# A change to a kernel

A Trainium2 kernel in raw Bass. Each change is traced through the code before it is run; then its result is given, and at the end why.

## The inputs

From the reference program:

~~~python
kernel_name = 'mk_adaln_attn_ffn_d2_seqx_r4_0cb072'
~~~

The reference program's inputs, by name, type and shape:

~~~text
x: float32 [8, 512, 256]
condB_tauraws: float32 [8]
cond_256: float32 [8, 64]
condB_bn2: float32 [8]
cond_1024: float32 [8, 256]
itok_B_0_7: int32 [8]
itok_B_0_6: int32 [8]
L0_cond_tau_ctx: float32 []
L0_cond_Wg: float32 [256, 512]
L0_cond_bg: float32 [256]
L0_cond_Wn1: float32 [64, 256]
L0_cond_bn1: float32 [64]
L0_cond_Wsoma: float32 [256, 256]
L0_cond_bsoma: float32 [256]
L0_cond_Wtemp: float32 [256, 256]
L0_cond_btemp: float32 [256]
L0_cond_Wout: float32 [256, 256]
L0_cond_gamma: float32 [256]
L0_cond_beta: float32 [256]
L0_attn_W_in: float32 [1024, 256]
L0_attn_conv_w: float32 [512, 1, 4]
L0_attn_conv_b: float32 [512]
L0_attn_W_x: float32 [96, 512]
L0_attn_W_dt: float32 [512, 64]
L0_attn_b_dt: float32 [512]
L0_attn_A_raw: float32 [16, 512]
L0_attn_D: float32 [512]
L0_attn_W_out: float32 [256, 512]
L0_cond2_weight: float32 [8, 256, 256]
L0_cond2_bias: float32 [8, 256]
L0_ffn_Wg: float32 [256, 8]
L0_ffn_bg: float32 [8]
L0_ffn_W1: float32 [8, 256, 512]
L0_ffn_b1: float32 [8, 512]
L0_ffn_W2: float32 [8, 512, 256]
L0_ffn_b2: float32 [8, 256]
L1_cond_wi: float32 [1024, 256]
L1_cond_wo: float32 [256, 1024]
L1_cond_common_wi_a: float32 [16, 256]
L1_cond_common_wi_b: float32 [1024, 16]
L1_cond_common_wo_a: float32 [16, 1024]
L1_cond_common_wo_b: float32 [256, 16]
L1_cond_experts_wi_a: float32 [8, 16, 256]
L1_cond_experts_wi_b: float32 [8, 1024, 16]
L1_cond_experts_wo_a: float32 [8, 16, 1024]
L1_cond_experts_wo_b: float32 [8, 256, 16]
L1_attn_Wq: float32 [512, 256]
L1_attn_Wk: float32 [512, 256]
L1_attn_Wv: float32 [2048, 256]
L1_cond2_down_w: float32 [8, 256, 128]
L1_cond2_down_b: float32 [8, 128]
L1_cond2_up_w: float32 [8, 128, 256]
L1_cond2_up_b: float32 [8, 256]
L1_cond2_ln_g: float32 [8, 256]
L1_cond2_ln_b: float32 [8, 256]
L1_ffn_Wg: float32 [256, 32]
L1_ffn_W1: float32 [32, 256, 128]
L1_ffn_W2: float32 [32, 128, 256]
L1_ffn_W3: float32 [32, 256, 128]
L1_ffn_Ws1: float32 [256, 256]
L1_ffn_Ws2: float32 [256, 256]
L1_ffn_Ws3: float32 [256, 256]
~~~

## The kernel

This version passes the check below. Parts that the changes do not touch are left out, as marked.

~~~python
from contextlib import ExitStack
import numpy as np
import concourse.bass as bass
from concourse import mybir
F32 = mybir.dt.float32
BF16 = mybir.dt.bfloat16
I32 = mybir.dt.int32
ALU = mybir.AluOpType
ACT = mybir.ActivationFunctionType
X = mybir.AxisListType.X
P = 128
B = 8
T = 512
TT = T // P
D = 256
# ... lines 16 to 27 left out
NH, RH = 8, 64
# ... lines 29 to 31 left out
N = B * T
CAP = 4 * (B * T * K1) // E1
# ... lines 34 to 36 left out
GR = 4
# ... lines 38 to 43 left out
        self.E, self.K = experts, chosen
# ... lines 45 to 52 left out
M1 = Mixture(E1, K1, CAP)
class Tensors:
    pass
class Chain:
    def __init__(self, eng, sem):
        self.eng, self.sem, self.n = eng, sem, 0
    def step(self, ins):
        ins.then_inc(self.sem, 1)
        self.n += 1
    def all_but(self, k):
        if self.n > k:
            self.eng.wait_ge(self.sem, self.n - k)
    def link(self, ins):
        self.step(ins)
        self.eng.wait_ge(self.sem, self.n)
def build(nc, a, out):
    with ExitStack() as ctx:
# ... lines 70 to 74 left out
        def sem(name, scope=ctx):
            s = scope.enter_context(nc.semaphore(name))
            sems.append(s)
            return s
# ... lines 79 to 89 left out
        tile_no = sb("tile_no", [P, -(-M1.tiles // P)])
# ... lines 91 to 98 left out
        tab_e = sb("tab_e", [1, M1.tiles], I32)
        tab_z = sb("tab_z", [1, M1.tiles], I32)
# ... lines 101 to 103 left out
        for M, n in ((M0, "0"), (M1, "1")):
            M.sorted = dram("sorted" + n, [M.places, ROW])
            M.slots = dram("slots" + n, [P * M.tiles + N * M.K + P * TT * M.K, D])
            M.pairs = M.slots[P * M.tiles:, :]
            M.weight = dram("weight" + n, [B + 1, P, TT * M.K])
        x1d = dram("x1d", [B, P, DC, T])
        modd = dram("modd", [NTR, T])
        bcd = dram("bcd", [2, 2 * NS, T])
        resd = dram("resd", [B, P, TT, D])
# ... lines 113 to 117 left out
        with ExitStack() as st:
            with nc.Block() as block:
                @block.gpsimd
                def _(pool):
                    pool.memset(zeros[:], 0.0).then_inc(masks, 1)
                    for t, v in ((epst, EPS), (ones, 1.0), (mean, 1.0 / D), (ident, 0.0), (tri, 1.0), (carry, 0.0)):
                        pool.memset(t[:], v).then_inc(masks, 1)
                    pool.wait_ge(masks, 7)
                    pool.affine_select(out=ident[:, :], in_=ident[:, :], compare_op=ALU.not_equal, fill=1.0,
                                       base=0, pattern=[[-1, P]], channel_multiplier=1).then_inc(masks, 1)
                    pool.affine_select(out=tri[:, :], in_=tri[:, :], compare_op=ALU.is_ge, fill=0.0,
                                       base=0, pattern=[[1, P]], channel_multiplier=-1).then_inc(masks, 1)
                    pairs = dict(pattern=[[K1, TT], [1, K1]], channel_multiplier=TT * K1)
                    small = dict(allow_small_or_imprecise_dtypes=True)
                    pool.iota(off[:, 0:E0], pattern=[[M0.region, E0]], base=-1, channel_multiplier=0, **small).then_inc(masks, 1)
                    pool.iota(off[:, E0:], pattern=[[M1.region, E1]], base=-1, channel_multiplier=0, **small).then_inc(masks, 1)
                    pool.iota(steps[:, :], pattern=[[P, N // P]], base=0, channel_multiplier=0, **small).then_inc(masks, 1)
                    pool.iota(tile_no[:, :], pattern=[[P, -(-M1.tiles // P)]], base=0, channel_multiplier=1, **small).then_inc(masks, 1)
                    pool.iota(own[:, :, :], base=0, **pairs, **small).then_inc(masks, 1)
                    number_slots(pool, M0).then_inc(masks, 1)
                @block.sync
                def _(sp):
                    sp.wait_ge(masks, 1)
                    for M in (M0, M1):
                        sp.dma_start(M.sorted[M.spare:M.spare + P, :], zeros[:, :]).then_inc(scratch, 16)
                    for q in range(TT * K0):
                        sp.dma_start(M0.pairs[N * K0 + P * q:N * K0 + P * (q + 1), :], zeros[:, 0:D]).then_inc(scratch, 16)
                    sp.dma_start(M0.weight[B], zeros[:, 0:TT * K0]).then_inc(scratch, 16)
                    sp.wait_ge(scratch, (3 + TT * K0) * 16)
        def load_first(st):
# ... lines 148 to 181 left out
            with nc.Block() as block:
                @block.sync
                def _(sp):
                    for t, name in loads:
                        sp.dma_start(t if isinstance(t, bass.AP) else t[:], a[name]).then_inc(ld, 16)
                    sp.dma_start(tau[:, 0:NTR], a["tau"].partition_broadcast(P)).then_inc(ld, 16)
                    sp.dma_start(tau[:, NTR:NTR + 1], a["tau_ctx"].partition_broadcast(P)).then_inc(ld, 16)
                    sp.dma_start(bn2[:, :], a["bn2"].rearrange("(d o) -> d o", o=1)).then_inc(ld, 16)
                    sp.dma_start(bg0[:, :], a["bg0"].partition_broadcast(P)).then_inc(ld, 16)
                    sp.wait_ge(ld, 16 * (len(loads) + 4))
                @block.scalar
                def _(act):
                    act.wait_ge(ld, 16 * (len(loads) + 4))
                    act.wait_ge(exps, 1)
                    act.activation(alpha[:, :], tau[:, :], ACT.Exp).then_inc(exps, 1)
                    act.activation(An[:, :, :], An[:, :, :], ACT.Exp).then_inc(exps, 1)
                    act.wait_ge(exps, 4)
                    act.activation(blend[:, :, :], blend[:, :, :], ACT.Exp).then_inc(exps, 1)
                @block.vector
                def _(dve):
# ... lines 202 to 204 left out
                    ch.step(dve.tensor_copy(ones_b[:, :], ones[:, :]))
                    ch.step(dve.tensor_copy(tri_b[:, :], tri[:, :]))
                    for j in range(JI):
                        for s in range(4):
                            ch.step(dve.tensor_scalar(Dc[:, j, s, :], ident[:, :], cw[:, j, s:s + 1], None, ALU.mult))
                        k = 5 * DC + 1 + 2 * JI + j
                        ch.step(dve.tensor_scalar(Dg[:, j, :], ident[:, :], vec[:, k:k + 1], None, ALU.mult))
# ... lines 212 to 227 left out
                    for j in range(DC):
                        for d in range(NTR):
                            ch.step(dve.tensor_scalar(mix[:, j, d, :], ident[:, :], blend[:, j, d:d + 1], None, ALU.mult))
            return (Wg, Wn1, Wn2, Wsoma, Wtemp, WoutC, Win, Wxd, Wxbc, Wdt, Wo, Wg0, bg0, vec, cw, An, alpha, bn2,
                    mix, Dg, Dc, h1, dts)
        def load_second(st):
# ... lines 234 to 245 left out
            with nc.Block() as block:
                @block.gpsimd
                def _(pool):
                    pool.memset(carry[:], 0.0).then_inc(clear, 1)
                    number_slots(pool, M1).then_inc(clear, 1)
                @block.sync
                def _(sp):
                    for t, name in ((wi, "wi"), (wo, "wo"), (Wg1, "Wg1"),
                                    (Wq, "Wq"), (Wk, "Wk"), (Wv, "Wv"), (Wsh, "Wsh")):
                        sp.dma_start(t if isinstance(t, bass.AP) else t[:], a[name]).then_inc(ld, 16)
            return wi, wo, Lr, Wg1, Wq, Wk, Wv, Wsh, ld
        for M, n in ((M0, "first"), (M1, "second")):
# ... lines 258 to 274 left out
        stage = ctx.enter_context(ExitStack())
# ... lines 276 to 304 left out
        def product(pe, dst, pairs, done=None):
            for i, (lhsT, rhs) in enumerate(pairs):
                last = pe.matmul(dst, lhsT, rhs, start=(i == 0), stop=(i == len(pairs) - 1))
            if done is not None:
                last.then_inc(done, 1)
        def choose(dve, ch, gate_exp, logits, probs, tmp, srt, small, E, K, k=0):
# ... lines 311 to 318 left out
            for t in range(TT):
                ch.step(dve.max(srt[:, t, :], probs[:, t, :]))
            ch.all_but(0)
# ... lines 322 to 325 left out
            for t in range(TT):
                ch.step(dve.tensor_tensor_scan(tmp[:, 2, t, :], tmp[:, 1, t, :], tmp[:, 1, t, :], 0.0,
                                               ALU.add, ALU.max))
            ch.all_but(0)
# ... lines 330 to 363 left out
        def route_tensors(M, st, R):
# ... lines 365 to 375 left out
            v.pw = sb("pw", [P, TT, K], scope=st)
# ... lines 377 to 389 left out
        def count_choices(pe, M, v, bank, k=0):
# ... lines 391 to 399 left out
        def select(dve, ch, M, v, bank, bias=None, k=0):
# ... lines 401 to 416 left out
        def place_pairs(dve, ch, M, v, bank, limit=False, k=0):
            E, K = M.E, M.K
            base = off[:, 0:E0] if M is M0 else off[:, E0:]
            pb, wgt, tmp, srt, small, pl, pw = v.pb, v.wgt, v.tmp, v.srt, v.small, v.pl, v.pw
# ... lines 421 to 424 left out
            ch.step(dve.tensor_tensor(carry[:, 0:E], carry[:, 0:E], ps[:, bank, TT * E:(TT + 1) * E], ALU.add))
# ... lines 426 to 433 left out
            for t in range(TT):
                ch.step(dve.max(srt[:, t, :], tmp[:, 1, t, :]))
            ch.all_but(0)
            ch.link(dve.tensor_scalar(pl[:, :, :], srt[:, :, 0:K], -1.0, float(M.none), ALU.mult, ALU.add))
            dve.tensor_copy(new_slot[:, :, :], slot[:, :, :]).then_inc(r_pl, 1)
            ch.link(dve.scalar_tensor_tensor(out=pw[:, :, :], in0=pl[:, :, :], scalar=float(M.none),
                                             in1=own[:, :, 0:K], op0=ALU.is_equal, op1=ALU.mult))
            dve.tensor_tensor(new_pl[:, :, 0:K], pl[:, :, :], pw[:, :, :], ALU.add).then_inc(r_pl, 1)
            dve.wait_ge(r_pl, (2 + K) * k + 1)
            ch.step(dve.tensor_scalar(slot[:, :, :], slot[:, :, :], float(T * K), None, ALU.add))
            for i in range(K):
# ... lines 445 to 447 left out
                dve.tensor_reduce(pw[:, :, i], tmp[:, 2], X, ALU.add).then_inc(r_pl, 1)
                dve.wait_ge(r_pl, (2 + K) * k + i + 3)
        def store_weights(sp, b, M, v, k=0):
            sp.wait_ge(r_pl, (2 + M.K) * (k + 1))
            sp.dma_start(M.weight[b], v.pw[:, :, :].rearrange("p t k -> p (t k)")).then_inc(r_out, 16)
        def second_tensors(st):
            v = route_tensors(M1, st, K1)
# ... lines 455 to 462 left out
        def second_pe(pe, v, part):
            if part == 0:
                route_logits(pe, M1, 7, ya, Wg1)
# ... lines 466 to 476 left out
            elif part == 4:
                pe.wait_ge(h_hh, ES)
                count_choices(pe, M1, v, 7)
# ... lines 480 to 499 left out
        def second_dve(dve, v):
            ch = Chain(dve, r_st)
            select(dve, ch, M1, v, 7)
            second_hidden(dve, v)
            place_pairs(dve, ch, M1, v, 7, limit=True)
# ... lines 505 to 515 left out
        def second_store(sp, b, v):
            store_weights(sp, b, M1, v)
            sp.wait_ge(h_acc, 2)
            sp.dma_start(resd[b], v.res[:, :, :]).then_inc(r_out, 16)
            sp.wait_ge(r_out, 32)
        def route_second_last(b, loads):
            with ExitStack() as st:
                v = second_tensors(st)
                m = table_tensors(M1, st)
                with nc.Block() as block:
                    @block.gpsimd
                    def _(pool):
                        send_rows(pool, M1, v)
                        pool.wait_ge(M1.listed, 16 * TT * K1 * (b + 1))
                    @block.tensor
                    def _(pe):
                        second_pe(pe, v, 0)
                        count_choices(pe, M1, v, 2)
                        second_pe(pe, v, 1)
                        turn_table(pe, m)
                        second_pe(pe, v, 2)
                        second_pe(pe, v, 3)
                        pe.wait_ge(h_hh, ES)
                        second_pe(pe, v, 5)
                    @block.scalar
                    def _(act):
                        second_act(act, v, 0)
                        second_act(act, v, 1)
                        pad_regions(act, M1, E1 // 2, E1 // 2)
                        second_act(act, v, 2)
                        second_act(act, v, 3)
                    @block.vector
                    def _(dve):
                        ch = Chain(dve, r_st)
                        select(dve, ch, M1, v, 7)
                        place_pairs(dve, ch, M1, v, 2, limit=True)
                        tile_table(dve, M1, m)
                        second_hidden(dve, v)
                        second_sum(dve, v)
                    @block.sync
                    def _(sp):
                        pad_regions(sp, M1, 0, E1 // 2)
                        second_store(sp, b, v)
                        sp.wait_ge(M1.padded, 16 * E1)
                        sp.wait_ge(M1.loaded, 16 * len(loads))
# ... lines 561 to 593 left out
        def route_dve(dve, n, v, ch, k=0):
# ... lines 595 to 622 left out
        def cond_pe(pe, n, c, k):
# ... lines 624 to 647 left out
            elif n in (3, 4, 5, 6):
                for d in (2 * (n - 3), 2 * (n - 3) + 1):
# ... lines 650 to 652 left out
                    for j in range(DC):
                        ins = pe.matmul(ps[:, 6 + j, :], mix[:, j, d, :], c.tr[:, d % 2, j, :],
                                        start=(d == 0), stop=(d == NTR - 1))
                    ins.then_inc(c_sum, 1)
# ... lines 657 to 699 left out
        def cond_dve(dve, n, c, ch, k):
# ... lines 701 to 705 left out
            elif n in (3, 4, 5, 6):
                if n == 3:
                    dve.wait_ge(c_wg, DC * (k + 1))
                    ch.step(dve.tensor_tensor(c.gated[:, :, :], x[:, :, :], c.wg[:, :, :], ALU.mult))
                for d in (2 * (n - 3), 2 * (n - 3) + 1):
                    dve.wait_ge(c_mb[d % 4], 32 * k + 16 * (d // 4 + 1))
                    ch.all_but(0)
# ... lines 713 to 719 left out
                    for j in range(DC):
                        ins = dve.tensor_tensor_scan(c.tr[:, d % 2, j, :], alpha[:, d:d + 1].to_broadcast([P, T]),
                                                     c.gm[:, j, :], 0.0, ALU.mult, ALU.add)
                        if j < DC - 1:
                            ch.step(ins)
                    ins.then_inc(c_tr, 1)
# ... lines 726 to 730 left out
            elif n == 8:
                dve.wait_ge(c_std, k + 1)
                ch.link(dve.reciprocal(c.rstd, c.std))
                for j in range(DC):
                    ch.step(dve.scalar_tensor_tensor(out=y[:, j, :], in0=c.oc[:, j, :], scalar=gamma[:, j:j + 1],
                                                     in1=c.rstd, op0=ALU.mult, op1=ALU.mult))
                for j in range(DC):
                    ch.all_but(0 if j else 1)
# ... lines 739 to 750 left out
        def ahead_pe(pe, n, m, k):
# ... lines 752 to 757 left out
            elif n in (9, 10):
                for j in (2 * (n - 9), 2 * (n - 9) + 1):
                    pe.wait_ge(m_tap, JI * k + j + 1)
                    for s in range(4):
                        ins = pe.matmul(ps[:, 4 + j, s:T], Dc[:, j, 3 - s, :], m.xs[:, j, 0:T - s],
                                        start=(s == 0), stop=(s == 3))
                    ins.then_inc(m_conv, 1)
# ... lines 765 to 882 left out
        def route_last(b, loads):
            M = M0
            with ExitStack() as st:
# ... lines 886 to 888 left out
                with nc.Block() as block:
                    @block.sync
                    def _(sp):
                        sp.dma_start(x1d[b], xm[:, :, :]).then_inc(r_out, 16)
                        load_experts(sp, M, loads)
                        sp.wait_ge(r_out, 32)
                        sp.wait_ge(M.padded, 16 * M.E)
                        sp.wait_ge(M.loaded, 16 * len(loads))
                    @block.gpsimd
                    def _(pool):
                        send_rows(pool, M, v)
                        pool.wait_ge(M.listed, 16 * TT * M.K * (b + 1))
                    @block.tensor
                    def _(pe):
                        for n in range(9):
                            route_pe(pe, n, v)
                        turn_table(pe, m)
                    @block.scalar
                    def _(act):
                        for n in range(9):
                            route_act(act, n, v)
                        pad_regions(act, M, 0, M.E)
                        store_weights(act, b, M, v)
                    @block.vector
                    def _(dve):
                        rt = Chain(dve, r_st)
                        for n in range(9):
                            route_dve(dve, n, v, rt)
                        rt.all_but(0)
                        tile_table(dve, M, m)
        def mixers(m):
            v, c = m.v, m.c
            last = NS * B
            def behind(b):
                return b - 1 if 1 <= b < B else None
            def next_up(b):
                return b + 1 if b + 1 < B else None
            with nc.Block() as block:
                @block.sync
                def _(sp):
# ... lines 929 to 952 left out
                    for b in range(B):
                        k, kc = behind(b), next_up(b)
                        for n in range(NS):
                            N = NS * b + n
# ... lines 957 to 964 left out
                            if n == 10 and b + 2 < B:
# ... lines 966 to 978 left out
                            sp.dma_start(M1.pairs[P * N:P * (N + 1), :], zeros[:, 0:D]).then_inc(z_slots, 16)
                            if n == 13 and kc is not None:
                                store_rows_bc(sp, c, kc)
                    load_subject(B - 1)
                    sp.wait_ge(f_w, 16 * B)
                    sp.wait_ge(z_slots, 16 * last)
                @block.gpsimd
                def _(pool):
                    pool.memset(m.dA[:, :, :, 0:1], 0.0).then_inc(s_cut, 1)
                    for k in range(B - 1):
                        send_rows_in_turn(pool, M0, v, k)
                        pool.wait_ge(M0.listed, 16 * TT * M0.K * (k + 1))
                @block.tensor
                def _(pe):
                    def add_state(N):
                        pe.wait_ge(s_pd, N + 1)
                        for j in range(JI):
                            ins = pe.matmul(ps[:, j, :], ident[:, :], m.hs[:, N % 3, j, :], start=False,
                                            stop=(N % NS == NS - 1))
                        ins.then_inc(s_acc, 1)
# ... lines 999 to 1014 left out
                    for b in range(B):
# ... lines 1016 to 1037 left out
                    pe.wait_ge(s_y, JI * B)
                    out_product()
                @block.scalar
                def _(act):
# ... lines 1042 to 1055 left out
                    for b in range(B):
# ... lines 1057 to 1072 left out
                def _(dve):
# ... lines 1074 to 1110 left out
                    for b in range(B):
                        k, kc = behind(b), next_up(b)
                        for n in range(NS):
                            N = NS * b + n
# ... lines 1115 to 1132 left out
                    gate(B - 1)
                    add_out(B - 1)
        def experts(M, wu, wd, biases=None):
# ... lines 1136 to 1138 left out
            with ExitStack() as st:
# ... lines 1140 to 1178 left out
                with nc.Block() as block:
                    @block.sync
                    def _(sp):
                        def load_rows(t, r, s, row):
                            reuse(sp, e_tx, t - 3)
                            reuse(sp, e_id, t - 3)
                            sp.dma_start(xg[:, s, :], M.sorted[bass.ds(row, P), :]).then_inc(M.gathered[s], 16)
                        pipeline(sp, 0, reader(sp, tab_z, M.spare), (0, load_rows))
                        for s in range(4):
                            sp.wait_ge(M.stored[s], 16 * (NT // 4))
                    @block.gpsimd
                    def _(pool):
                        def keep_slots(t):
                            pool.wait_ge(M.gathered[t % 4], 16 * (t // 4 + 1))
                            pool.tensor_scalar(idt[:, t:t + 1], xg[:, t % 4, D:D + 1], spare[:, t:t + 1], None, ALU.max).then_inc(e_id, 1)
                        def scatter(t):
                            pool.wait_ge(e_id, t + 1)
                            pool.wait_ge(e_od, t + 1)
                            pool.indirect_dma_start(M.slots, bass.IndirectOffsetOnAxis(idt[:, t:t + 1], 0),
                                                    og[:, t % 4, :], None).then_inc(M.stored[t % 4], 16)
                        pool.iota(spare[:, :], pattern=[[P, NT]], base=0, channel_multiplier=1,
                                  allow_small_or_imprecise_dtypes=True).then_inc(e_sp, 1)
                        pool.wait_ge(e_sp, 1)
                        for t in range(AHEAD):
                            keep_slots(t)
                        for t in range(NT):
                            scatter(t)
                            if t + AHEAD < NT:
                                keep_slots(t + AHEAD)
                    @block.tensor
                    def _(pe):
                        def turn_rows(t, r, s, _):
                            pe.wait_ge(M.gathered[s], r * 16 + 16)
                            reuse(pe, e_cx, t - 1)
                            for j in range(DC):
                                ins = pe.transpose(ps[:, s % 2, j * P:(j + 1) * P], xg[:, s, j * P:(j + 1) * P], ident[:, :])
                            ins.then_inc(e_tx, 1)
# ... lines 1216 to 1220 left out
                        def turn_hidden(t, r, s, _):
                            pe.wait_ge(e_hid, t + 1)
                            reuse(pe, e_ch, t - 1)
                            for j in range(JK):
                                ins = pe.transpose(ps[:, 4 + s % 2, j * P:(j + 1) * P], hd[:, s % 2, j * P:(j + 1) * P],
                                                   ident[:, :])
                            ins.then_inc(e_th, 1)
# ... lines 1228 to 1232 left out
                        pipeline(pe, 4, reader(pe, tab_e, E - 1), (0, turn_rows), (1, up), (3, turn_hidden), (4, down))
                    @block.scalar
                    def _(act):
                        def copy_rows(t, r, s, _):
                            act.wait_ge(e_tx, t + 1)
                            reuse(act, e_up, t - 1)
                            act.activation(xT[:, s % 2, :], ps[:, s % 2, 0:D], ACT.Copy).then_inc(e_cx, 1)
                        def silu(t, r, s, _):
                            act.wait_ge(e_up, t + 1)
                            reuse(act, e_hid, t - 1)
                            act.activation(pre[:, s % 2, 0:H1], ps[:, 2 + s % 2, 0:H1], ACT.Silu).then_inc(e_act, 1)
                        def gelu(t, r, s, _):
                            act.wait_ge(e_pre, t + 1)
                            reuse(act, e_th, t - 1)
                            act.activation(hd[:, s % 2, :], pre[:, s % 2, :], ACT.Gelu).then_inc(e_hid, 1)
                        def copy_hidden(t, r, s, _):
                            act.wait_ge(e_th, t + 1)
                            reuse(act, e_dn, t - 1)
                            act.activation(hT[:, s % 2, :], ps[:, 4 + s % 2, 0:JK * P], ACT.Copy).then_inc(e_ch, 1)
                        pipeline(act, 3, None, (0, copy_rows), (1, silu if gated else gelu), (3, copy_hidden))
                    @block.vector
                    def _(dve):
                        def gate(t, r, s, _):
                            dve.wait_ge(e_act, t + 1)
                            reuse(dve, e_th, t - 1)
                            dve.tensor_tensor(hd[:, s % 2, :], pre[:, s % 2, 0:H1], ps[:, 2 + s % 2, H1:2 * H1],
                                              ALU.mult).then_inc(e_hid, 1)
                        def add_bias(t, r, s, e):
                            dve.wait_ge(e_up, t + 1)
                            reuse(dve, e_hid, t - 1)
                            dve.tensor_tensor(pre[:, s % 2, :], ps[:, 2 + s % 2, 0:width], biases[0][:, e, :],
                                              ALU.add).then_inc(e_pre, 1)
                        def finish(t, r, s, e):
                            dve.wait_ge(e_dn, t + 1)
                            reuse(dve, M.stored[s], r * 16)
                            if gated:
                                ins = dve.tensor_copy(og[:, s, :], ps[:, 6 + s % 2, 0:D])
                            else:
                                ins = dve.tensor_tensor(og[:, s, :], ps[:, 6 + s % 2, 0:D], biases[1][:, e, :], ALU.add)
                            ins.then_inc(e_od, 1)
                        pipeline(dve, 4, None if gated else reader(dve, tab_e, E - 1), (1, gate if gated else add_bias), (4, finish))
        def fetch_first(sp, b):
            for t in range(TT):
                sp.dma_start(rg[:, t, :], M0.pairs.rearrange("(b t p k) d -> b t p (k d)", t=TT, p=P, k=K0)[b, t]
# ... lines 1277 to 1283 stand in the diff
                acc = sb("qacc", [P, GR, TT, D], scope=st)
# ... lines 1285 to 1337 stand in the diff
            v.yy = sb("ayy", [P, DC, T], scope=st)
            v.yc = sb("ayc", [P, DC, T], scope=st)
            v.sq = sb("asq", [P, DC, T], scope=st)
            v.sd = sb("asd", [P, T], scope=st)
            v.rstd = sb("arstd", [P, T], scope=st)
            return v
        def adapter_pe(pe, v, part):
            if part == 0:
                product(pe, ps[:, 5, :], [(wa[:, k * P:(k + 1) * P], xa[:, k, :]) for k in range(DC)], d_z)
            elif part == 1:
                pe.wait_ge(d_za, 1)
                for j in range(DC):
                    product(pe, ps[:, 6 - j, :], [(wa[:, DC * P + j * P:DC * P + (j + 1) * P], v.z[:, :])], d_u)
            elif part == 2:
                pe.wait_ge(d_y, DC)
                product(pe, ps[:, 7, :], [(mean[:, :], v.yy[:, k, :]) for k in range(DC)], d_mn)
            else:
                pe.wait_ge(d_sq, DC)
                product(pe, ps[:, 6, :], [(mean[:, :], v.sq[:, k, :]) for k in range(DC)], d_var)
        def adapter_act(act, v, part):
            vec2 = wa[:, DC * P + D:]
            if part == 0:
                act.wait_ge(d_z, 1)
                act.activation(v.z[:, :], ps[:, 5, :], ACT.Relu, bias=vec2[:, 0:1]).then_inc(d_za, 1)
            elif part == 1:
                for j in range(DC):
                    act.wait_ge(d_yc, j + 1)
                    act.activation(v.sq[:, j, :], v.yc[:, j, :], ACT.Square).then_inc(d_sq, 1)
            else:
                act.wait_ge(d_var, 1)
                act.activation(v.sd[:, :], ps[:, 6, :], ACT.Sqrt, bias=epst[:, :]).then_inc(d_sd, 1)
        def adapter_sum(dve, v):
            bu = wa[:, DC * P + D + 1:DC * P + D + 3]
            for j in range(DC):
                dve.wait_ge(d_u, j + 1)
                dve.scalar_tensor_tensor(out=v.yy[:, j, :], in0=ps[:, 6 - j, :], scalar=bu[:, j:j + 1],
                                         in1=xa[:, j, :], op0=ALU.add, op1=ALU.add).then_inc(d_y, 1)
            dve.wait_ge(d_mn, 1)
            for j in range(DC):
                dve.wait_ge(d_y, j + 1)
                dve.tensor_tensor(v.yc[:, j, :], v.yy[:, j, :], ps[:, 7, :], ALU.subtract).then_inc(d_yc, 1)
        def adapter_norm(dve, v):
            ch = Chain(dve, d_st)
            lng, lnb = wa[:, DC * P + D + 3:DC * P + D + 5], wa[:, DC * P + D + 5:]
# ... lines 1382 to 1384 left out
            for j in range(DC):
                ch.step(dve.scalar_tensor_tensor(out=ya[:, j, :], in0=v.yc[:, j, :], scalar=lng[:, j:j + 1],
                                                 in1=v.rstd[:, :], op0=ALU.mult, op1=ALU.mult))
            for j in range(DC):
                ch.all_but(1)
                ch.step(dve.tensor_scalar(ya[:, j, :], ya[:, j, :], lnb[:, j:j + 1], None, ALU.add))
        def adapter_last(loads):
            with ExitStack() as st:
                v = adapter_tensors(st)
                with nc.Block() as block:
                    @block.sync
                    def _(sp):
                        load_experts(sp, M1, loads)
                    @block.tensor
                    def _(pe):
                        for part in range(4):
                            adapter_pe(pe, v, part)
                    @block.scalar
                    def _(act):
                        for part in range(3):
                            adapter_act(act, v, part)
                    @block.vector
                    def _(dve):
                        adapter_sum(dve, v)
                        adapter_norm(dve, v)
# ... lines 1410 to 1415 left out
        def combine_and_feed(b, before):
            M = M0
            with ExitStack() as st:
                acc = sb("qacc", [P, TT, D], scope=st)
# ... lines 1420 to 1426 left out
                with nc.Block() as block:
                    @block.sync
                    def _(sp):
                        sp.dma_start(x[:, :, :], x1d[b]).then_inc(q_ld, 16)
                    @block.tensor
                    def _(pe):
                        for i in range(4):
                            q = slice(2 * R * i, 2 * R * (i + 1))
# ... lines 1435 to 1437 left out
                        for t in range(TT):
                            pe.wait_ge(q_acc, t + 1)
                            for j in range(DC):
                                pe.transpose(ps[:, j, t * P:(t + 1) * P], acc[:, t, j * P:(j + 1) * P],
# ... lines 1442 to 1446 left out
                        for f in range(JF):
# ... lines 1448 to 1453 left out
                            if f == 2:
                                if before is not None:
                                    pe.wait_ge(d_y, DC)
                                for h in range(2):
                                    for i in range(4):
                                        q = slice(2 * R * i, 2 * R * (i + 1))
# ... lines 1460 to 1465 left out
                        for k in range(JF):
                            pe.wait_ge(l_r, k + 1)
                            for j in range(DC):
                                ins = pe.matmul(ps[:, 6 + j, :], woe[:, k, j * P:(j + 1) * P], hid[:, k, :],
                                                start=(k == 0), stop=(k == JF - 1))
                        ins.then_inc(l_o, 1)
                    @block.scalar
                    def _(act):
                        if before is not None:
                            adapter_act(act, v, 0)
                        for f in range(JF):
                            act.wait_ge(l_h, f + 1)
                            act.activation(hid[:, f, :], ps[:, 1 + f % 2, :], ACT.Relu).then_inc(l_r, 1)
                            if before is not None and f in (2, 5):
                                adapter_act(act, v, 1 + f // 4)
                        act.wait_ge(l_o, 1)
                        for j in range(DC):
                            act.activation(y[:, j, :], ps[:, 6 + j, :], ACT.Copy).then_inc(l_oc, 1)
                    @block.vector
                    def _(dve):
                        ch = Chain(dve, q_st)
                        for t in range(TT):
# ... lines 1488 to 1490 left out
                            ch.link(dve.tensor_scalar(acc[:, t, :], rg[:, t, 0:D], pw[:, 2 * t:2 * t + 1], None, ALU.mult))
                            dve.scalar_tensor_tensor(out=acc[:, t, :], in0=rg[:, t, D:2 * D],
                                                     scalar=pw[:, 2 * t + 1:2 * t + 2],
                                                     in1=acc[:, t, :], op0=ALU.mult, op1=ALU.add).then_inc(q_acc, 1)
# ... lines 1495 to 1500 left out
                        dve.wait_ge(q_ld, 16)
# ... lines 1502 to 1515 left out
        def attention(b, before):
            NPJ = NH + 4 * TT
            with ExitStack() as st:
                Q = sb("Q", [P, NH // 2, T], scope=st)
                Kt = sb("Kt", [P, NH // 2, T], scope=st)
                V = sb("V", [P, TT, NH * D], scope=st)
# ... lines 1522 to 1532 left out
                with nc.Block() as block:
                    @block.gpsimd
                    def _(pool):
                        if before is not None:
                            send_rows(pool, M1, v)
                            pool.wait_ge(M1.listed, b * (16 * TT * K1))
                    @block.sync
                    def _(sp):
                        sp.dma_start(ids[0:1, 1:2], a["profile"][b]).then_inc(d_id, 16)
                        sp.wait_ge(d_id, 16)
                        profile = sp.value_load(ids[0:1, 1:2], min_val=0, max_val=7)
                        sp.dma_start(wa[:, :], a["Wad"][profile]).then_inc(d_w, 16)
                        load_lora(sp, b + 1)
                        fetch_first(sp, b + 1)
                        if before is not None:
                            second_store(sp, before, v)
                        sp.wait_ge(d_w, 16)
                    @block.tensor
                    def _(pe):
                        def project(i):
# ... lines 1553 to 1559 left out
                            if i < NH:
                                W, j = (Wq, i) if i < NH // 2 else (Wk, i - NH // 2)
                                pairs = [(W[:, k, j * P:(j + 1) * P], y[:, k, :]) for k in range(DC)]
                            else:
                                t, n = (i - NH) // 4, (i - NH) % 4
                                pairs = [(y[:, k, t * P:(t + 1) * P], Wv[:, k, n * 512:(n + 1) * 512])
                                         for k in range(DC)]
                            product(pe, ps[:, bank_of(i), :], pairs, a_pj)
                        def scores(u):
# ... lines 1569 to 1573 left out
                            for tt in range(2):
                                t = 2 * q + tt
                                for hh in range(2):
                                    o = RH * hh
                                    ins = pe.matmul(ps[:, 2 * hh + tt, :], Q[o:o + RH, i, t * P:(t + 1) * P],
                                                    Kt[o:o + RH, i, :], start=True, stop=True)
                            ins.then_inc(p_s, 1)
                        def turn(u, m):
# ... lines 1582 to 1587 left out
                            for s in range(4):
                                ins = pe.transpose(ps[:, 4 + m % 2, s * P:(s + 1) * P],
                                                   pp[:, u % 2, s, m * P:(m + 1) * P], ident[:, :])
                            ins.then_inc(p_tp, 1)
                        def values(h):
# ... lines 1593 to 1597 left out
                            for j in range(DC):
                                for m in range(TT):
                                    ins = pe.matmul(ps[:, 6 + j, :], V[:, m, h * D + j * P:h * D + (j + 1) * P],
                                                    pT[:, i % 2, h % 2, m, :], start=(h == 0 and m == 0),
                                                    stop=(h == NH - 1 and m == TT - 1))
                            ins.then_inc(p_pv, 1)
# ... lines 1604 to 1678 left out
                    def _(dve):
# ... lines 1680 to 1703 left out
                        maxima(0)
                        normalise(0)
                        for u in range(NH):
                            if u + 1 < NH:
                                maxima(u + 1)
                            turned(u, 1)
                            if u + 1 < NH:
                                normalise(u + 1)
                            turned(u, 3)
                        dve.wait_ge(p_pv, NH)
                        for j in range(DC):
                            ch.step(dve.tensor_tensor(xa[:, j, :], x[:, j, :], ps[:, 6 + j, :], ALU.add))
        def clear_semaphores():
            nums = sorted(s.num for s in sems[first_sem:])
            heads = [n for n in nums if n - 1 not in nums]
            tails = [n for n in nums if n + 1 not in nums]
            with nc.Block() as block:
                @block.sync
                def _(sp):
                    for head, tail in zip(heads, tails):
                        sp.sem_clear(range(head, tail + 1))
        with ExitStack() as st:
            ws = sb("ws", [P, DC * D + DC], scope=st)
            xm = sb("xm", [P, DC, T], scope=st)
            (Wg, Wn1, Wn2, Wsoma, Wtemp, WoutC, Win, Wxd, Wxbc, Wdt, Wo, Wg0, bg0, vec, cw, An, alpha, bn2,
             mix, Dg, Dc, h1, dts) = load_first(st)
            bg, bsoma, btemp, gamma, beta = (vec[:, DC * i:DC * (i + 1)] for i in range(5))
            bn1 = vec[:, 5 * DC:5 * DC + 1]
            convb, bdt = (vec[:, 5 * DC + 1 + JI * i:5 * DC + 1 + JI * (i + 1)] for i in range(2))
            with ExitStack() as st1:
                mixers(mixer_tensors(st1))
                clear_semaphores()
            W0u = sb("W0u", [P, E0, DC, H0], scope=st)
            W0d = sb("W0d", [P, E0, JH, D], scope=st)
            b1 = sb("b1", [P, E0, H0], scope=st)
            b2 = sb("b2", [P, E0, D], scope=st)
            loads = [(W0u[:, :, :, :], a["W0u"]), (W0d[:, :, :, :], a["W0d"]),
                     (b1[:, :, :].rearrange("p e h -> p (e h)"), a["b1"].partition_broadcast(P)),
                     (b2[:, :, :].rearrange("p e h -> p (e h)"), a["b2"].partition_broadcast(P))]
            route_last(B - 1, loads)
            clear_semaphores()
            experts(M0, W0u, W0d, biases=(b1, b2))
            clear_semaphores()
        stage.close()
# ... lines 1748 to 1755 stand in the diff
        l_w, l_lo, l_h, l_r = (sem("l_" + n, stage) for n in ("lora_loaded", "first_product", "hidden_product",
                                                             "hidden_relu"))
        l_o, l_oc = sem("l_out_product", stage), sem("l_out_copied", stage)
        a_pj, a_ea = sem("a_projected", stage), sem("a_copied", stage)
        d_id, d_w, d_z, d_za, d_u, d_y = (sem("d_" + n, stage) for n in ("profile_loaded", "weights", "down_product", "relu",
                                                                 "up_product", "sum_ready"))
        d_mn, d_yc, d_sq, d_var, d_sd, d_st = (sem("d_" + n, stage) for n in ("mean", "centred", "squares", "variance",
                                                                      "deviation", "dve_step"))
        p_s, p_mx, p_ex, p_nm, p_st = (sem("p_" + n, stage) for n in ("scores", "maxima", "exps", "normalised", "dve_step"))
        p_wm = sem("p_exponential_loaded", stage)
        p_tp, p_ta, p_td, p_pv = (sem("p_" + n, stage) for n in ("turned", "copied_act", "copied_dve", "values"))
        with ExitStack() as st:
            wi, wo, Lr, Wg1, Wq, Wk, Wv, Wsh, weights_in = load_second(st)
            wa = sb("wa", [P, DC * P + D + 7], scope=st)
            xa = sb("xa", [P, DC, T], scope=st)
            ya = sb("ya", [P, DC, T], scope=st)
            pw = sb("pw_next", [P, TT * K0], scope=st)
            rg = sb("rg", [P, TT, K0 * D], scope=st)
            with nc.Block() as block:
                @block.sync
                def _(sp):
                    load_lora(sp, 0)
                    fetch_first(sp, 0)
                    sp.wait_ge(weights_in, 16 * 7)
            clear_semaphores()
            combine_and_feed(0, None)
            attention(0, None)
            clear_semaphores()
            with nc.Fori(1, B) as b:
                combine_and_feed(b, b - 1)
                attention(b, b - 1)
                clear_semaphores()
            W1u = sb("W1u", [P, E1, DC, 2 * H1], scope=st)
            W1d = sb("W1d", [P, E1, 1, D], scope=st)
            loads = [(W1u[:, :, :, :], a["W1u"]), (W1d[:, :, :, :], a["W1d"])]
            adapter_last(loads)
            route_second_last(B - 1, loads)
            clear_semaphores()
            experts(M1, W1u, W1d)
            clear_semaphores()
        combine_second()
def kxm(w):
    w = np.asarray(w)
    return np.ascontiguousarray(w.reshape(w.shape[0] // P, P, w.shape[1]).transpose(1, 0, 2))
# ... lines 1800 to 1808 left out
def arrays_of(i):
# ... lines 1810 to 1812 left out
    h = {
        "x": g["x"].transpose(0, 2, 1).reshape(B, DC, P, T).transpose(0, 2, 1, 3),
# ... lines 1815 to 1834 left out
        "subject": np.concatenate([g["itok_B_0_7"], np.zeros(1, np.int32)]).reshape(B + 1, 1, 1), "profile": g["itok_B_0_6"].reshape(B, 1, 1),
# ... lines 1836 to 1848 left out
def kernel(**inputs):
# ... lines 1850 to 1855 left out
    out = nc.dram_tensor("out", (B, T, D), F32, kind="ExternalOutput").ap()
# ... lines 1857 to 1859 left out
~~~

## The check

Each version is built for the chip and then run in the instruction-level simulator with its race detector on. The run must end, and the outputs must be finite and agree with the reference within bounds. A version can fail by a data race, a semaphore race, a deadlock, NaN or inf, wrong values, a read of memory that it has not written, or a refusal by the build. The simulator fills memory that was never written with NaN and refuses most reads of bytes that still belong to an earlier tile.

## Change 1, to the kernel above

~~~diff
--- before.py
+++ after.py
@@ -1277,7 +1277,7 @@
                              ).then_inc(M0.fetched[t], 16)
             sp.dma_start(pw[:, :], M0.weight[b]).then_inc(M0.fetched[TT], 16)
         def combine_second():
-            M, H = M1, TT // 2
+            M = M1
             with ExitStack() as st:
                 pw = sb("qpw", [P, B, TT * M.K], scope=st)
                 rg = sb("qrg", [P, GR, TT, M.K * D], scope=st)
@@ -1285,53 +1285,46 @@
                 with nc.Block() as block:
                     @block.sync
                     def _(sp):
-                        def load(r):
+                        sp.dma_start(pw[:, :, :], M.weight[0:B].rearrange("b p c -> p b c")).then_inc(q_ld, 16)
+                        for r in range(B):
                             s = r % GR
-                            for h in range(2):
-                                half = slice(H * h, H * (h + 1))
+                            for t in range(TT):
                                 if r >= GR:
-                                    sp.wait_ge(q_out[s][h], 16 * (r // GR))
-                                sp.dma_start(acc[:, s, half, :], resd[r][:, half, :]).then_inc(q_res[s][h], 16)
-                                sp.dma_start(rg[:, s, half, :],
-                                             M.pairs.rearrange("(b t p k) d -> b p t (k d)", t=TT, p=P, k=M.K)[r][:, half, :]
-                                             ).then_inc(q_res[s][h], 16)
-                        def store(r):
+                                    sp.wait_ge(q_out[s][t], 16 * (r // GR))
+                                sp.dma_start(acc[:, s, t, :], resd[r][:, t, :]).then_inc(q_res[s][t], 16)
+                                sp.dma_start(rg[:, s, t, :],
+                                             M.slots.rearrange("(b t p k) d -> b t p (k d)", t=TT, p=P, k=M.K)[r, t]
+                                             ).then_inc(q_res[s][t], 16)
+                        for s in range(GR):
+                            for t in range(TT):
+                                sp.wait_ge(q_out[s][t], 16 * (B // GR))
+                    @block.scalar
+                    def _(act):
+                        for r in range(B):
                             s = r % GR
-                            for h in range(2):
-                                half = slice(H * h, H * (h + 1))
-                                sp.wait_ge(q_acc, H * (2 * r + h + 1))
-                                sp.dma_start(out.rearrange("b (t p) d -> b p t d", p=P)[r][:, half, :],
-                                             acc[:, s, half, :]).then_inc(q_out[s][h], 16)
-                        sp.dma_start(pw[:, :, :], M.weight[0:B].rearrange("b p c -> p b c")).then_inc(q_ld, 16)
-                        for r in range(GR):
-                            load(r)
-                        for r in range(B):
-                            store(r)
-                            if r + GR < B:
-                                load(r + GR)
-                        for s in range(GR):
-                            for h in range(2):
-                                sp.wait_ge(q_out[s][h], 16 * (B // GR))
+                            for t in range(TT):
+                                act.wait_ge(q_acc, TT * r + t + 1)
+                                act.dma_start(out.rearrange("b (t p) d -> b t p d", p=P)[r, t], acc[:, s, t, :]
+                                              ).then_inc(q_out[s][t], 16)
                     @block.vector
                     def _(dve):
                         ch = Chain(dve, q_st)
                         dve.wait_ge(q_ld, 16)
                         for r in range(B):
                             s = r % GR
-                            for h in range(2):
-                                dve.wait_ge(q_res[s][h], 32 * (r // GR + 1))
+                            for t in range(TT):
+                                dve.wait_ge(q_res[s][t], 32 * (r // GR + 1))
                                 for k in range(M.K):
-                                    for t in range(H * h, H * (h + 1)):
-                                        if k:
-                                            ch.all_but(H - 1 if k < M.K - 1 else H * (h + 1) - 1 - t)
-                                        ins = dve.scalar_tensor_tensor(
-                                            out=acc[:, s, t, :], in0=rg[:, s, t, k * D:(k + 1) * D],
-                                            scalar=pw[:, r, M.K * t + k:M.K * t + k + 1], in1=acc[:, s, t, :],
-                                            op0=ALU.mult, op1=ALU.add)
-                                        if k < M.K - 1:
-                                            ch.step(ins)
-                                        else:
-                                            ins.then_inc(q_acc, 1)
+                                    if k:
+                                        ch.all_but(0)
+                                    ins = dve.scalar_tensor_tensor(
+                                        out=acc[:, s, t, :], in0=rg[:, s, t, k * D:(k + 1) * D],
+                                        scalar=pw[:, r, M.K * t + k:M.K * t + k + 1], in1=acc[:, s, t, :],
+                                        op0=ALU.mult, op1=ALU.add)
+                                    if k < M.K - 1:
+                                        ch.step(ins)
+                                    else:
+                                        ins.then_inc(q_acc, 1)
         def adapter_tensors(st):
             v = Tensors()
             v.z = sb("az", [P, T], scope=st)
@@ -1748,8 +1741,8 @@
         del sems[stage_sem:]
         h_up, h_si, h_hh, h_dn, h_acc, h_xt, h_st = (sem("shared_" + n, stage) for n in ("up", "silu", "hidden", "down", "accumulated",
                                                                             "x_turned", "stored"))
-        q_res = [[sem(f"combine_loaded_{r}_{h}", stage) for h in range(2)] for r in range(GR)]
-        q_out = [[sem(f"combine_out_stored_{r}_{h}", stage) for h in range(2)] for r in range(GR)]
+        q_res = [[sem(f"combine_loaded_{r}_{t}", stage) for t in range(TT)] for r in range(GR)]
+        q_out = [[sem(f"combine_out_stored_{r}_{t}", stage) for t in range(TT)] for r in range(GR)]
         l_wi, l_do, l_wo = sem("l_first_weight_ready", stage), sem("l_second_product", stage), sem("l_second_weight_ready", stage)
         q_x, l_id = sem("combine_x_ready", stage), sem("l_subject_loaded", stage)
         q_ld, q_acc, q_tr, q_st = (sem("combine_" + n, stage) for n in ("loaded", "summed", "turned", "step"))
~~~

### Trace

1. The diff, hunk by hunk.
 - `M, H = M1, TT // 2` becomes `M = M1`; the half-size constant goes.
 - Sync body of `combine_second`: the half-batch `load`/`store` helpers become a loop over r and t. It loads `acc[:, s, t, :]` from `resd[r][:, t, :]` and `rg[:, s, t, :]` from `M.slots...[r, t]`, where the old source was `M.pairs...`. Semaphores are `q_res[s][t]` and `q_out[s][t]`.
 - New scalar body: waits `q_acc`, then stores `acc[:, s, t, :]` to `out` with `q_out[s][t]`.
 - Vector body: one t at a time, with `ch.all_but(0)` between values of k.
 - Semaphore creation: `q_res` and `q_out` go from GR×2 to GR×TT each.

2. Vector counts. With TT = 4, GR = 4, B = 8, the trip r=0, t=0 waits `q_res[0][0] >= 32`. The two loads give 16 each, so 32 is the full count of both. At r=4 the wait is 64, and at r=7 it is 64 on slot 3. Could a partial count of a later trip fill an earlier wait? The loads for r=4 are issued only after `sp.wait_ge(q_out[0][t], 16)`, which follows the sum of r=0, which itself followed count 32. Only one pair is in flight per semaphore, so the DMA rule in the Trainium skill ("DMA: Bandwidth & Descriptors") that only the full count means landed is met.

3. Chain on the accumulator. For each t, the k=0 step writes `acc` and increments `q_st`. `ch.all_but(0)` then waits for all steps before k=1 reads `acc`. The final k increments `q_acc` after earlier ones finished. The read-after-write is covered by a semaphore at every k.

4. Scalar stores. `q_acc` is incremented once per (r, t), all by the vector engine in order. Trip r=0, t=0 waits 1; r=4, t=2 waits 19; r=7, t=3 waits 32 = TT*B. At the wait for n, the nth sum is the one that raised it. Operands: `out...[r, t]` is [P, D] and `acc[:, s, t, :]` is [P, D]. A plain copy from the scalar queue is hardware-generated and legal.

5. Buffer reuse and deadlock. Could loading `acc` or `rg` for r=4 overwrite data still in use? The `q_out[s][t] >= 16` wait means the store of r=0 landed in full, and that store waited for the last sum reading `rg`. Could sync stall before issuing what the vector needs? Sync issues r=0..3 with no waits, and then blocks only on stores that scalar issues independently. The closing waits ask 16*(8 // 4) = 32, which two stores per slot supply. No cycle appears.

6. Semaphore space. Each list grows from 8 to 16, which is 16 more in all. The total cannot be formed because many names are in left-out lines; the printed second-stage names number below the 256 on the core, of which some are reserved. `clear_semaphores` goes by `sems`, which still contains every new one.

7. The `rg` source. The kernel has `M.slots = dram("slots" + n, [P * M.tiles + N * M.K + P * TT * M.K, D])` and `M.pairs = M.slots[P * M.tiles:, :]`. The old source began after `P * M.tiles` rows. The new one, `M.slots.rearrange("(b t p k) d -> b t p (k d)", ...)[r, t]`, begins at row 0. Does row 0 hold pair results? Batch r, tile t now reads rows P*K*(4r + t) onward, so r=0, t=0 reads rows 0 to P*K − 1, inside the first `P * M.tiles` rows.

8. Who writes those first rows? In `experts`, `keep_slots` computes the maximum of `xg[:, t % 4, D:D + 1]` and `spare[:, t:t + 1]`, with `spare` from an iota equal to 128t + p. Thus a row whose stored slot is 0 (padding, or the zeroed spare rows of `sorted`) goes to row 128t + p. A row carrying a real pair whose slot is at or above `P * M.tiles` goes to the pair region instead. `number_slots` is left out, but fetching from `M0.pairs` by batch in `fetch_first`, and the old `M1.pairs` fetch, fit only slots lying in that region.

9. Are unused front rows filled elsewhere? The printed zeroing is `sp.dma_start(M1.pairs[P * N:P * (N + 1), :], zeros[:, 0:D])`, which touches only the pair region. A front row 128t + p is therefore written only when place p of tile t is padding. A tile carrying real pairs leaves its real places' front rows unwritten. For example, if tile 0 holds a full expert block, rows 0 to 127 receive nothing.

10. Consequence. Batch 0, t=0 loads such rows into `rg`, and the DMA itself completes normally. The vector computes `rg * pw + acc`. Unwritten DRAM holds NaN, so `acc` becomes NaN even where a weight is zero, and the scalar store puts it in `out`. Where a front row happens to be written by padding, the value is finite but unrelated to the pair.

11. Does the `rearrange` even split? It needs `P*tiles + N*K + P*TT*K` divisible by TT*P*K, so `M1.tiles` must be a multiple of TT*K1. The constants and the `Mixture` body are left out, and `NT // 4` shows only a multiple of 4. A refusal by the build is possible but not shown by any printed line.

12. Weighing. The synchronisation of the new tiling closes everywhere traced. The moved base of the `rg` read is wrong on every schedule: it reads the padding dump area, most of which no printed instruction writes. The forecast is NaN reaching `out`; next likely are an indivisible shape refused by the build, an explicit report of an unwritten read, and finite wrong values if the front rows happened to be filled.

Verdict before the run: it produces NaN or inf (chance of passing: 3 in 100).

### Result

The version produced NaN or inf.

~~~text
NonfiniteError: slots1 has 120832 nan elements, 92.1875%
~~~

## Trying a fix

Steps 7 to 10 found it. `slots1` is `M1.slots`; 120832 / 0.921875 is 131072 elements, or 512 rows of `D` = 256, one (r, t) load if `K1` is 4. NaN fills 472 rows. The read needs the `M.pairs` base, as `fetch_first` uses.

~~~diff
--- before.py
+++ after.py
@@ -1294,5 +1294,5 @@
                                 sp.dma_start(acc[:, s, t, :], resd[r][:, t, :]).then_inc(q_res[s][t], 16)
                                 sp.dma_start(rg[:, s, t, :],
-                                             M.slots.rearrange("(b t p k) d -> b t p (k d)", t=TT, p=P, k=M.K)[r, t]
+                                             M.pairs.rearrange("(b t p k) d -> b t p (k d)", t=TT, p=P, k=M.K)[r, t]
                                              ).then_inc(q_res[s][t], 16)
                         for s in range(GR):
~~~

`M.pairs` has `N * K + P * TT * K` rows, which is `B + 1` whole batches, so the split is exact and index `[r, t]` names the rows that the old half-batch load read. Those rows were zeroed and then scattered into. The shape of each load is unchanged. The remaining risk is a fault in the new tiling hidden by the early stop, but its load, sum and store waits close for all eight batches and the build has already accepted the added semaphores. Chance of passing: 96 in 100.

The patched version passed the check.

The pass confirms the `M.pairs` base and, with it, the per-tile waits in the simulator's check; the patched version was not run on a chip. The patch cures the fault: it takes back only the moved source of the `rg` load and keeps the new tiling. The cause counts step 10 among the finders, but the report names `slots1`, not `out`. "Those rows were zeroed" rests on the left-out value of `NS`, and "then scattered into" rests on the left-out `number_slots`.

## Why change 1 failed

The deciding rule comes from the code: a view's base row is part of the address. `M.pairs = M.slots[P * M.tiles:, :]` makes row 0 of the view row `P * M.tiles` of the tensor. Before the change, the load went through that view and so met the rows that the zero fill and the scatter aim at. A chip would be harmed too: its first loads would read leftovers or padding results in place of the pair outputs.

The trace in hindsight. Steps 7 to 9 decided it: base row 0, the `spare` maximum, and the zero fill on the pair region alone.

Step 10 is not borne out in its path, where "the DMA itself completes normally" and the sum and store then put NaN in `out`. The message names the source of the load, so the stop is likely at that read. The forecast in step 12 repeats "NaN reaching `out`", though it lists a report of an unwritten read as an alternative.

The result settles the doubt in step 11: the program was built and ran, so the split is even. Step 6 rested on left-out names, and step 8 on the left-out `number_slots`. The waits of steps 2 to 5 stand unchanged in the patched version, which passed.

To carry over. When a rewritten load names a whole scratch tensor in place of an offset view of it, check the view's base row and which writes fill the rows that the load now reads.
